# A change to a kernel

A Trainium2 kernel in raw Bass. Each change is traced through the code before it is run; then its result is given, and at the end why.

## The inputs

The reference program's inputs, by name, type and shape:

~~~text
L0_attn_base: bfloat16 [8, 512, 256]
L0_attn_Wq: bfloat16 [256, 256]
L0_attn_bq: bfloat16 [256]
L0_attn_Wk: bfloat16 [256, 256]
L0_attn_bk: bfloat16 [256]
L0_attn_Wv: bfloat16 [256, 256]
L0_attn_bv: bfloat16 [256]
L0_attn_Wo: bfloat16 [256, 256]
L0_attn_bo: bfloat16 [256]
L0_ffn_gate_w: float32 [8, 256]
L0_ffn_gate_b: float32 [8]
L0_ffn_w1: bfloat16 [8, 176, 256]
L0_ffn_w2: bfloat16 [8, 256, 176]
L0_ffn_w3: bfloat16 [8, 176, 256]
L0_ffn_sw1: bfloat16 [176, 256]
L0_ffn_sw2: bfloat16 [256, 176]
L0_ffn_sw3: bfloat16 [176, 256]
L1_attn_W_in: float32 [1280, 256]
L1_attn_W_dt: float32 [512, 128]
L1_attn_b_dt: float32 [512]
L1_attn_conv_w: float32 [512, 1, 4]
L1_attn_conv_b: float32 [512]
L1_attn_A_log: float32 [512, 16]
L1_attn_D_param: float32 [512]
L1_attn_W_out: float32 [256, 512]
L1_ffn_W_fc: float32 [1024, 256]
L1_ffn_W_proj: float32 [256, 1024]
~~~

## The kernel

This version passes the check below. Parts that the changes do not touch are left out, as marked.

~~~python
from contextlib import ExitStack
import concourse.bass as bass
from concourse import mybir
F32 = mybir.dt.float32
BF16 = mybir.dt.bfloat16
ALU = mybir.AluOpType
ACT = mybir.ActivationFunctionType
AX = mybir.AxisListType
P = 128
NBATCH = 8
T = 512
NT = T // P
D = 256
KD = D // P
HEADS = 2
ATTN_SCALE = 0.08837890625
NEXP = 8
INTER = 176
ROUTED = NEXP * INTER
HID = ROUTED + INTER
MCH = (HID + P - 1) // P
RCH = ROUTED // P
LASTM = HID - (MCH - 1) * P
DIN = 512
CT = DIN // P
NST = 16
NXB = 4
Y_LAG = 5
TAPS = 4
FF = 1024
FM = FF // P
GROUP = 64
PER = 64
EPER = 2 * PER
LPER = 3 * PER
BPER = 4 * PER
LN_EPS = 1e-5
F32_EPS = 1.1920929e-07
ZC, XC, BC, CC, DC = 0, 512, 576, 640, 1152
WCOLS = 1280
XE, XB = 3, 4
C_BANK, CONV_BANK, D_BANK = (2, 1, 2, 0), (0, 2, 1, 0), (2, 1, 0, 2)
class Seq:
    def __init__(self, n, reg=None, unit=PER):
        self.n, self.reg, self.par, self.unit = n, reg, n % 2, unit
    def count(self, per, c):
        if self.reg is None:
            return self.n * per + c
        return (self.reg if per == self.unit else self.reg * (per // self.unit)) + (self.n * per + c)
    def moved(self, by):
        return Seq(self.n + by, self.reg, self.unit)
def is_seq(s, n):
    return s.reg is None and s.n == n
def wait(eng, sem, value):
    if not (isinstance(value, int) and value <= 0):
        eng.wait_ge(sem, value)
def counted(eng, value):
    return value if isinstance(value, int) else eng.to_reg(value)
def rounds_norm(site, add=None):
    r = [[("V", (site, "stats"))], [("V", (site, "aggr"))], [("V", (site, "eps"))],
         [("G", (site, "rstd"))], [("V", (site, "shift"))], [("A", (site, "apply"))]]
    if add:
        r.append([(add, (site, "add"))])
    return r
def by_tile(product, site):
    r = [[("P", (product, t))] for t in range(NT)]
    r[2].append(("V", (site, "stats0")))
    return r
def rounds_norm_bf16(site, add=None):
    r = [[("V", (site, "stats"))], [("V", (site, "aggr"))], [("V", (site, "round"))], [("V", (site, "eps16"))],
         [("G", (site, "root"))], [("V", (site, "center"))], [("V", (site, "inverse"))], [("V", (site, "divide"))]]
    if add:
        r.append([(add, (site, "add"))])
    return r
def pipelined(stages, items):
    placed = [(st[2] if len(st) > 2 else d, st[0], st[1]) for d, st in enumerate(stages)]
    depth = max(d for d, _, _ in placed)
    return [[(e, (name, i - d)) for d, e, name in reversed(placed) if 0 <= i - d < items]
            for i in range(items + depth)]
def placed_at(*steps):
    out = [[] for _ in range(1 + max(at for at, _, _ in steps))]
    for at, e, step in steps:
        out[at].append((e, step))
    return out
# ... lines 85 to 157 left out
def gate_rounds():
    r = []
    for i in range(CT):
        r += [[("P", ("z", i))], [("A", ("z_tanh", i))], [("V", ("z_silu", i))]]
        if i > 0:
            r[-3].append(("V", ("gated_y", i - 1)))
    return r
def quant_rounds():
    r = []
    for w in range(2):
        r += [[(e, (n, w))] for e, n in (("S", "load"), ("V", "cast"), ("V", "abs"), ("V", "sum"), ("V", "mean"),
                                         ("V", "clip"), ("V", "above"), ("V", "below"), ("V", "plus"), ("V", "minus"),
                                         ("V", "sign"), ("V", "scale"))]
        for h in range(2):
            r += [[("P", ("turn", 2 * w + h))], [("A", ("turned", 2 * w + h))]]
    return r
EARLY, LATE, BACK, QUANT, GATE = early_rounds(), late_rounds(), back_rounds(), quant_rounds(), gate_rounds()
COST = {
# ... lines 176 to 186 left out
HOP = 4
OWN = 3
def cost(rnd):
    def of(step):
        name = step if isinstance(step, str) else step[1] if isinstance(step[1], str) else step[0]
        return COST.get(name, OWN)
    return HOP + max([OWN] + [sum(of(step) for e, step in rnd if e == engine) for engine in "PAGV"])
def place_of(rounds, step):
    return next(k for k, rnd in enumerate(rounds) if any(st == step for _, st in rnd))
def places(rounds):
    at = {}
    for r in rounds:
        for e, step in r:
            at.setdefault(e, {})[step] = len(at.get(e, {})) + 1
    return at
EARLY_AT, LATE_AT, BACK_AT, QUANT_AT = places(EARLY), places(LATE), places(GATE + BACK), places(QUANT)
assert all(len(at) <= EPER for at in EARLY_AT.values()) and all(len(at) <= LPER for at in LATE_AT.values())
assert all(len(at) <= BPER for at in BACK_AT.values())
EARLY_BANK = {("qk", 0): "x_turned", ("qk", 1): ("qk_out", 0), ("qk", 2): ("qk_out", 1), ("qk", 3): ("qk_out", 2),
# ... lines 206 to 211 left out
def sandwich(nc, base, wqT, bq, wkT, b_k, wvT, bv, woT, bo, gateT, gate_b, w1T, w3T, w2T, winT, wdtT, b_dt,
             conv_w, conv_b, a_log, d_param, woutT, w_fc, w_proj, ident, tri, sel_e, sel_n, out):
    c_rows = nc.dram_tensor("c_rows", [2, CT, P, T], F32).ap()
    ctx = ExitStack()
    with ctx:
        def sb(name, shape, dt=F32):
            return ctx.enter_context(nc.sbuf_tensor(name, shape, dt))
        def sem(name):
            return ctx.enter_context(nc.semaphore(name))
# ... lines 221 to 260 left out
        NC, NDA, NDB, NS, NP = 5, 4, 2, 3, 4
# ... lines 262 to 266 left out
        def view(arena, at, shape, dt=F32):
            n = 1
            for s in shape:
                n *= s
            words = n if dt == F32 else n // 2
            v = arena[:, at:at + words]
            if dt != F32:
                v = v.bitcast(dt)
            if len(shape) == 1:
                return v
            names = "abcd"[:len(shape)]
            return v.rearrange(f"p ({' '.join(names)}) -> p {' '.join(names)}", **dict(zip(names[1:], shape[1:])))
# ... lines 279 to 298 left out
        def d_t(i):
            return view(arena_l, 3584 + T * i if i < 2 else 2560 + T * (i - 2), [T])
# ... lines 301 to 335 left out
        ps_b = ctx.enter_context(nc.psum_tensor("ps_b", [P, 2, T], F32))
        ps_y = ctx.enter_context(nc.psum_tensor("ps_y", [P, T], F32))
        ps_x = ctx.enter_context(nc.psum_tensor("ps_x", [P, 5, T], F32))
        def xb(i):
            return ps_x[:, i, :].bitcast(BF16)
        early = {e: sem(f"early_{n}_done") for e, n in zip("PAVG", ("pe", "act", "dve", "pool"))}
        late = {e: sem(f"late_{n}_done") for e, n in zip("PAVG", ("pe", "act", "dve", "pool"))}
        back = {e: sem(f"back_{n}_done") for e, n in zip("PAVG", ("pe", "act", "dve", "pool"))}
# ... lines 344 to 368 left out
        ready_conv = sem("ready_conv")
        quant = {e: sem(f"quant_{n}_done") for e, n in zip("PAVS", ("pe", "act", "dve", "dma"))}
        ATTN_N, GATE_N, MOE_N, SSM_N = 8, 5, 4, 5
        def ea(s, e, step):
            return s.count(EPER, EARLY_AT[e][step])
        def la(s, e, step):
            return s.count(LPER, LATE_AT[e][step])
        def bk(s, e, step):
            return s.count(BPER, BACK_AT[e][step])
        def slot(s, ct):
            return ct if ct < CT - 1 else CT - 1 + s.par
        def last_inc(at, e, step, ins, sems, per):
            n = len(at[e])
            ins.then_inc(sems[e], per - n + 1 if at[e][step] == n else 1)
        def e_done(e, step, ins):
            last_inc(EARLY_AT, e, step, ins, early, EPER)
        def l_done(e, step, ins):
            last_inc(LATE_AT, e, step, ins, late, LPER)
        def b_done(e, step, ins):
            last_inc(BACK_AT, e, step, ins, back, BPER)
        def parts_of(step):
            return step if isinstance(step, tuple) else (step, 0)
        def norm_stats(site, src, tiles=range(NT)):
            for t in tiles:
                ins = nc.vector.bn_stats(st6[site][:, t, :], src(t))
            return ins
        def norm_aggr(site):
            for t in range(NT):
                ins = nc.vector.bn_aggr(mv[site][:, t, :], st6[site][:, t, :])
            return ins
        def norm_eps(site):
            return nc.vector.tensor_scalar(ve[site][:], mv[site][:, :, 1], LN_EPS, None, ALU.add)
        def norm_rstd(site):
            return nc.gpsimd.tensor_tensor(rs[site][:], ve[site][:], mhalf[:], ALU.pow)
        def norm_shift(site, scale):
            return nc.vector.scalar_tensor_tensor(sh[site][:], mv[site][:, :, 0], -1.0, scale[:], ALU.mult, ALU.mult)
        def norm_apply(site, dst, src, scale):
            for t in range(NT):
                ins = nc.scalar.activation(dst(t), src(t), ACT.Identity, bias=sh[site][:, t:t + 1],
                                           scale=scale[:, t:t + 1])
            return ins
        def turn_bf16(dst_bank, src):
            for k in range(KD):
                for t in range(NT):
                    ins = nc.tensor.transpose(xb(dst_bank)[:, k * T + t * P:k * T + (t + 1) * P],
                                              src[:, t, k * P:(k + 1) * P], idb[:])
            return ins
        def project(dst, lo, n, rhs):
            i = 0
            for part in range(3):
                for k in range(KD):
                    ins = nc.tensor.matmul(dst, win[:, k, part, lo:lo + n], rhs[:, k, :],
                                           start=(i == 0), stop=(i == 5))
                    i += 1
            return ins
        def half_bank(bank, t):
            return ps_x[:, bank, (t % 2) * D:(t % 2 + 1) * D]
# ... lines 426 to 571 left out
        def back_pe(eng, s, step):
            name, i = parts_of(step)
            if name == "z":
                if i > 0:
                    eng.wait_ge(back["V"], bk(s, "V", ("z_silu", i - 1)))
                else:
                    wait(eng, back["A"], s.count(BPER, 0))
                    wait(eng, back["V"], s.count(BPER, 0))
                    if is_seq(s, 0):
                        eng.wait_ge(quant["A"], 4)
                ins = project(ps_x[:, XB, :], ZC + i * P, P, hT[:, s.par])
            elif name == "wout":
# ... lines 584 to 597 left out
            elif name == "fc":
                if i == 0 and is_seq(s, 0):
                    eng.wait_ge(quant["A"], 4)
                eng.wait_ge(back["A"], bk(s, "A", ("f_turned", 1) if i == 0 else ("relu", i - 1)))
                for k in range(KD):
# ... lines 603 to 631 left out
        def sums_at(j):
            n = j - 3
            if not 0 <= n < PER or n % NST == 0:
                return []
            return [n - 1, n] if n % NST == 1 else [n]
# ... lines 637 to 747 left out
        def free_slot(eng, s, ct):
            back_by = 1 if ct < CT - 1 else 2
            wait(eng, y_taken, s.count(PER, NST * (ct + 1) - back_by * PER))
# ... lines 751 to 780 left out
        def scan_act(eng, s, j, part):
            n = j + 1
            if part == 0 and 0 <= n < PER:
                ct, st = n // NST, n % NST
                if st == 0:
                    eng.wait_ge(late["G"], la(s, "G", ("delta", ct)))
                if n == 0 and is_seq(s, 0):
                    eng.wait_ge(ready_in, 1)
                wait(eng, scanned, s.count(PER, n - NDA + 1))
                nc.scalar.activation(decay[:, n % NDA, :], delta[:, slot(s, ct), :], ACT.Exp,
                                     scale=a_neg[:, ct, st:st + 1]).then_inc(decayed, 1)
# ... lines 792 to 795 left out
            def own(prev):
                eng.wait_ge(early["V"], ea(s, "V", prev))
# ... lines 798 to 914 left out
            def own(prev):
                eng.wait_ge(late["V"], la(s, "V", prev))
# ... lines 917 to 995 left out
        def b_psum():
            return ps_x[:, 1, 0:NT * 64].rearrange("p (t a b n) -> p t a b n", t=NT, a=2, b=2)
        def b_part(part):
            return bp[:, :, :, :, part * NST:(part + 1) * NST]
# ... lines 1000 to 1003 left out
            def own(prev):
                eng.wait_ge(back["V"], bk(s, "V", prev))
# ... lines 1006 to 1066 left out
                ct = j // NST
                if j % NST == 0:
                    eng.wait_ge(late["G"], la(s, "G", ("du", ct)))
                eng.wait_ge(b_spread, s.count(PER, j + 1))
                nc.vector.tensor_tensor(ps_b[:, j % NDB, :], du[:, slot(s, ct), :], ps_b[:, j % NDB, :],
                                        ALU.mult).then_inc(driven, 1)
            n = j - (Y_LAG if j < PER else 4)
            if part == 1 and 0 <= n < PER and n % NST == NST - 1:
                ct = n // NST
                eng.wait_ge(reduced, s.count(PER, n + 1))
                nc.vector.scalar_tensor_tensor(u[:, s.par, ct, :], u[:, s.par, ct, :], dpar[:, ct:ct + 1], ps_y[:],
                                               ALU.mult, ALU.add).then_inc(y_taken, NST)
        def scan_pool(eng, s, j, part):
            n = j - 2
            if part == 0 and 0 <= n < PER:
                eng.wait_ge(c_spread[n % 8], s.count(2 * PER, 16 * (n // 8 + 1)))
                wait(eng, reduced, s.count(PER, n + 1 - NP))
                eng.wait_ge(scanned, s.count(PER, n + 1))
                nc.gpsimd.tensor_tensor(prod[:, n % NP, :], state[:, n % NS, :], c_all[:, n % NC, :],
                                        ALU.mult).then_inc(multiplied, 1)
        def early_pool(eng, s, step):
            name, i = parts_of(step)
            tt = nc.gpsimd.tensor_tensor
            if i == "root":
                eng.wait_ge(early["V"], ea(s, "V", (name, "eps16")))
                ins = tt(sd[name][:], vb[name][:], hf4[:], ALU.pow)
            elif name == "gate_root":
                eng.wait_ge(early["V"], ea(s, "V", "gate_sum"))
                ins = tt(g_sc[:], g_sp[:], half[:].rearrange("p (t e) -> p t e", t=NT), ALU.pow)
            e_done("G", step, ins)
        def late_pool(eng, s, step):
            name, i = parts_of(step)
            tt = nc.gpsimd.tensor_tensor
            if i == "rstd":
                eng.wait_ge(late["V"], la(s, "V", (name, "eps")))
                ins = norm_rstd(name)
            elif name == "delta":
                eng.wait_ge(late["V"], la(s, "V", ("d_sum", i)))
                ins = tt(delta[:, slot(s, i), :], du[:, slot(s, i), :], delta[:, slot(s, i), :], ALU.add)
            elif name == "du":
                eng.wait_ge(late["G"], la(s, "G", ("delta", i)))
                eng.wait_ge(late["V"], la(s, "V", ("u", i)))
                ins = tt(du[:, slot(s, i), :], delta[:, slot(s, i), :], u[:, s.par, i, :], ALU.mult)
            l_done("G", step, ins)
        def back_pool(eng, s, step):
            name, i = parts_of(step)
            tt = nc.gpsimd.tensor_tensor
            if i == "rstd":
                eng.wait_ge(back["V"], bk(s, "V", (name, "eps")))
                ins = norm_rstd(name)
            elif name == "w":
                eng.wait_ge(back["A"], bk(s, "A", ("w", "apply")))
                wait(eng, out_stored, s.count(PER, 0))
                ins = tt(x3, x2[:, s.par], tn, ALU.add)
            elif name == "rms":
                eng.wait_ge(back["V"], bk(s, "V", "rms_eps"))
                ins = tt(rms_r[:], rms_e[:], mhalf[:], ALU.pow)
            elif name == "o":
                eng.wait_ge(back["A"], bk(s, "A", ("o", "apply")))
                ins = tt(x3, x3, tn, ALU.add)
            b_done("G", step, ins)
        def seq_rows(ap, s):
            i = s.n if s.reg is None else s.reg + s.n
            return ap[bass.ds(i, 1)].rearrange("o (t p) d -> p (o t) d", p=P)
        def early_sync(eng, s, step):
            if s.reg is None and s.n == NBATCH - 1:
                return
            eng.wait_ge(early["V"], ea(s, "V", "gate_rank"))
            eng.dma_start(x_in[:], seq_rows(base, s.moved(1))).then_inc(x_loaded, PER)
        def late_sync(eng, s, step):
            i = step[1]
            eng.wait_ge(late["A"], la(s, "A", ("c_out", i)))
            if i == 0:
                wait(eng, multiplied, s.count(PER, -PER))
            eng.dma_start(c_rows[s.par, i], cs[:, i % 2, :]).then_inc(c_stored[i % 2], 32)
        def back_sync(eng, s, step):
            eng.wait_ge(back["G"], bk(s, "G", ("o", "add")))
            eng.dma_start(seq_rows(out, s), x3).then_inc(out_stored, PER)
        def scan_sync(eng, s, j, part):
            if part > 0:
                return
            for n in range(NC) if j == -1 else [j + NC - 1] if 1 <= j <= PER - NC else []:
                stored = counted(eng, s.count(PER, PER)) if n == 0 else None
                used = counted(eng, s.count(PER, n - NC + 1 if n >= NC else 0))
                if n == 0:
                    for k in range(2):
                        eng.wait_ge(c_stored[k], stored)
                wait(eng, multiplied, used)
                rows = c_rows[s.par, n // NST].rearrange("(g n o) t -> n g o t", g=8, o=1)[n % NST]
                eng.dma_start(c_all[:, n % NC, :], rows.broadcast_to([8, NST, T])).then_inc(c_spread[n % 8], 16)
        def groups(v):
            return v.rearrange("p (g n) -> p g n", n=GROUP)
        def spread32(v):
            return v[:].rearrange("p (g o) -> p g o", o=1).broadcast_to([P, 32, GROUP])
        def quant_step(e, eng, step):
            name, w = step
            ts, tt = nc.vector.tensor_scalar, nc.vector.tensor_tensor
            def own(prev):
                eng.wait_ge(quant["V"], QUANT_AT["V"][(prev, w)])
            if name == "load":
                if w == 0:
                    src = w_fc.rearrange("(a p) d -> p a d", p=P)
                    dst = st_f.rearrange("p (a d) -> p a d", d=D)
                else:
                    eng.wait_ge(quant["V"], QUANT_AT["V"][("cast", 0)])
                    src = w_proj.rearrange("(a p) d -> p a d", p=P)
                    dst = st_f.rearrange("p (a d) -> p a d", d=FF)
                eng.dma_start(dst, src).then_inc(quant["S"], 16)
                return
            if name == "cast":
                eng.wait_ge(quant["S"], 16 * (w + 1))
                ins = nc.vector.tensor_copy(st_b, st_f)
            elif name == "abs":
                own("cast")
                ins = nc.vector.scalar_tensor_tensor(st_a, st_b, -1.0, st_b, ALU.mult, ALU.max)
            elif name == "sum":
                own("abs")
                ins = nc.vector.tensor_reduce(qsum[:], groups(st_a), AX.X, ALU.add)
            elif name == "mean":
                own("sum")
                ins = ts(qms[:], qsum[:], 1.0 / GROUP, None, ALU.mult)
            elif name == "clip":
                own("mean")
                ins = ts(qsc[:], qms[:], 1e-8, None, ALU.max)
            elif name == "above":
                own("clip")
                ins = ts(qthr[:], qsc[:], 257.0 / 512.0, None, ALU.mult)
            elif name == "below":
                own("above")
                ins = ts(qnth[:], qsc[:], -257.0 / 512.0, None, ALU.mult)
            elif name == "plus":
                own("below")
                ins = tt(groups(st_a), groups(st_b), spread32(qthr), ALU.is_gt)
            elif name == "minus":
                own("plus")
                if w == 1:
                    eng.wait_ge(quant["P"], 2)
                ins = tt(groups(st_q), groups(st_b), spread32(qnth), ALU.is_lt)
            elif name == "sign":
                own("minus")
                ins = tt(st_q, st_a, st_q, ALU.subtract)
            elif name == "scale":
                own("sign")
                ins = tt(groups(st_q), groups(st_q), spread32(qsc), ALU.mult)
            elif name == "turn":
                eng.wait_ge(quant["V"], QUANT_AT["V"][("scale", w // 2)])
                if w > 0:
                    eng.wait_ge(quant["A"], w)
                h = w % 2
                for a in range(8):
                    at = a * D + h * P if w < 2 else h * FF + a * P
                    ins = nc.tensor.transpose(xb(XB)[:, a * P:(a + 1) * P], st_q[:, at:at + P], idb[:])
            elif name == "turned":
                eng.wait_ge(quant["P"], w + 1)
                h = w % 2
                if w < 2:
                    ins = nc.scalar.copy(fcT[:, h, :], xb(XB))
                else:
                    ins = nc.scalar.copy(pjT[:, :, h * P:(h + 1) * P], xb(XB).rearrange("p (m d) -> p m d", m=FM))
            ins.then_inc(quant[e], 1)
        STEPS = range(-1, PER + 4)
        SLOTS = [(j, part, 1.0 if 0 <= j <= PER else 0.25) for j in STEPS for part in range(3)]
        def tagged(kind, s, rounds):
            return [[(kind, s, who, step) for who, step in rnd] for rnd in rounds]
        def in_slots(chain, weights):
            costs = [cost([(who, step) for _, _, who, step in rnd]) for rnd in chain]
            out, k, upto, begin = [[] for _ in weights], 0, weights[0], 0.0
            for rnd, c in zip(chain, costs):
                while begin >= upto and k < len(weights) - 1:
                    k += 1
                    upto += weights[k]
                out[k] += rnd
                begin += c * sum(weights) / sum(costs)
            return out
        def run_steps(e, eng, fns, steps):
            for kind, s, who, step in steps:
                if who == e:
                    if kind == "quant":
                        quant_step(e, eng, step)
                    else:
                        fns[kind](eng, s, step)
        def alone(e, eng, fns, chain, extra=None):
            for k, rnd in enumerate(chain):
                run_steps(e, eng, fns, rnd)
                if extra is not None:
                    extra(k)
        def together(e, eng, fns, *chains):
            weights = [1.0] * max(len(chain) for chain in chains)
            spread = [in_slots(chain, weights) for chain in chains]
            for k in range(len(weights)):
                for slots in spread:
                    run_steps(e, eng, fns, slots[k])
        def iteration(e, eng, fns, s, first=False):
            weights = [w for _, _, w in SLOTS]
            left = NBATCH - 1 - s.n if s.reg is None else 2
            chains = []
            if left >= 1:
                chains.append(in_slots(tagged("late", s.moved(1), LATE), weights))
            if left >= 2:
                chains.append(in_slots(tagged("early", s.moved(2), EARLY), weights))
            before = tagged("quant", None, QUANT) if first else tagged("back", s.moved(-1), BACK)
            chains.append(in_slots(before + tagged("back", s, GATE), weights))
            for k, (j, part, _) in enumerate(SLOTS):
                fns["scan"](eng, s, j, part)
                for slots in chains:
                    run_steps(e, eng, fns, slots[k])
        LOOPED = (NBATCH - 3) // 2
        def program(e, eng, scan_fn, early_fn, late_fn, back_fn, unit=PER, extra=None):
            fns = {"scan": scan_fn, "early": early_fn, "late": late_fn, "back": back_fn}
            alone(e, eng, fns, tagged("early", Seq(0), EARLY), extra)
            together(e, eng, fns, tagged("late", Seq(0), LATE), tagged("early", Seq(1), EARLY))
            iteration(e, eng, fns, Seq(0), first=True)
            with eng.Fori(0, 2 * unit * (LOOPED - 1) + 1, 2 * unit) as reg:
                iteration(e, eng, fns, Seq(1, reg, unit))
                iteration(e, eng, fns, Seq(2, reg, unit))
            for n in range(1 + 2 * LOOPED, NBATCH):
                iteration(e, eng, fns, Seq(n))
            alone(e, eng, fns, tagged("back", Seq(NBATCH - 1), BACK))
        block = ctx.enter_context(nc.Block())
        @block.sync
        def _(sp):
            sp.dma_start(x_in[:], seq_rows(base, Seq(0))).then_inc(x_loaded, PER)
            kp = lambda a: a.rearrange("(k p) n -> p k n", p=P)
            col = lambda a: a.rearrange("(t p) -> p t", p=P)
            with nc.allow_non_contiguous_dma("small columns"):
                sp.dma_start(idf[:], ident).then_inc(w_ident, 16)
                for dst, src in ((wq[:], kp(wqT)), (wk[:], kp(wkT)), (bqk[:, 0, :], col(bq)), (bqk[:, 1, :], col(b_k)),
                                 (wv[:], kp(wvT)), (bvo[:, 0, :], bv.rearrange("(o d) -> o d", o=1).broadcast_to([P, D])),
                                 (wo[:], kp(woT)), (bvo[:, 1, :], bo.rearrange("(o d) -> o d", o=1).broadcast_to([P, D]))):
                    sp.dma_start(dst, src).then_inc(w_attn, 16)
                sp.dma_start(win_f, kp(winT)).then_inc(w_in, 16)
                sp.dma_start(a_in[:], a_log.rearrange("(t p) n -> p t n", p=P)).then_inc(w_in, 16)
                sp.dma_start(b2[:], col(b_dt)).then_inc(w_in, 16)
                for dst, src in ((wg_f[:], kp(gateT)), (gb[:], gate_b.rearrange("(o d) -> o d", o=1).broadcast_to([P, NEXP])),
                                 (triu[:].rearrange("p a b -> p (a b)"), tri.broadcast_to([P, NEXP * NEXP])),
                                 (sel_cw[:], sel_e), (sel_b[:], sel_n.rearrange("p (a b) -> p a b", b=P)[:, :, 0:1])):
                    sp.dma_start(dst, src).then_inc(w_gate, 16)
                for dst, src in ((wdt[:], wdtT), (cw4[:], conv_w.rearrange("(t p) k -> p t k", p=P)), (cb[:], col(conv_b)),
                                 (dpar[:], col(d_param)), (wout[:], woutT.rearrange("(t p) d -> p t d", p=P))):
                    sp.dma_start(dst, src).then_inc(w_ssm, 16)
                for dst, src in ((w1[:], kp(w1T)), (w3[:], kp(w3T)),
                                 (w2[:, 0:MCH - 1, :], w2T[0:(MCH - 1) * P, :].rearrange("(m p) d -> p m d", p=P)),
                                 (w2[0:LASTM, MCH - 1, :], w2T[(MCH - 1) * P:, :])):
                    sp.dma_start(dst, src).then_inc(w_moe, 16)
            program("S", sp, scan_sync, early_sync, late_sync, back_sync, unit=1)
            sp.wait_ge(out_stored, PER * NBATCH)
        @block.tensor
        def _(pe):
            def extra(k):
                if k == place_of(EARLY, "wo_bias"):
                    pe.wait_ge(ready_taps, 1)
                    for ct in range(CT):
                        ins = nc.tensor.transpose(ps_x[:, 0, ct * P:(ct + 1) * P],
                                                  taps[:, ct].rearrange("p s h r -> p (s h r)"), idf[:])
                    ins.then_inc(taps_turned, 1)
            program("P", pe, scan_pe, early_pe, late_pe, back_pe, extra=extra)
        @block.scalar
        def _(act):
            nc.scalar.preload_act_table_set("exp_and_others")
            def extra(k):
                if k == place_of(EARLY, "x_turned"):
                    act.wait_ge(w_in, 48)
                    nc.scalar.activation(a_in[:], a_in[:], ACT.Exp).then_inc(ready_a, 1)
                elif k == place_of(EARLY, "wo_relu"):
                    act.wait_ge(taps_turned, 1)
                    nc.scalar.copy(wconv[:], ps_x[:, 0, :]).then_inc(ready_conv, 1)
            program("A", act, scan_act, early_act, late_act, back_act, extra=extra)
        @block.gpsimd
        def _(pool):
            program("G", pool, scan_pool, early_pool, late_pool, back_pool)
        @block.vector
        def _(dve):
            linked = [0]
            def link(ins):
                linked[0] += 1
                ins.then_inc(prep_link, 1)
                dve.wait_ge(prep_link, linked[0])
            ts, tt, copy = nc.vector.tensor_scalar, nc.vector.tensor_tensor, nc.vector.tensor_copy
            nc.vector.memset(half[:], 0.5)
            nc.vector.memset(mhalf[:], -0.5)
            nc.vector.memset(hf4[:], 0.5)
            begin = place_of(EARLY, ("x", "divide"))
            def prepare(at):
                if at == place_of(EARLY, ("x", "stats")):
                    dve.wait_ge(w_ident, 16)
                    copy(idb[:], idf[:]).then_inc(ready_ident, 1)
                elif at == begin:
                    dve.wait_ge(w_attn, 16 * ATTN_N)
                    link(copy(bqk_f[:], bqk[:]))
                elif at == begin + 2:
                    dve.wait_ge(w_in, 48)
                    for k in range(KD):
                        last = copy(win[:, k, 0, :], win_f[:, k, :])
                    link(last)
                elif at in (begin + 3, begin + 4):
                    k = at - begin - 3
                    link(tt(win_r[:, k, :], win_f[:, k, :], win[:, k, 0, :], ALU.subtract))
                elif at == begin + 5:
                    for k in range(KD):
                        last = copy(win[:, k, 1, :], win_r[:, k, :])
                    link(last)
                elif at in (begin + 6, begin + 7):
                    k = at - begin - 6
                    link(tt(win[:, k, 2, :], win_r[:, k, :], win[:, k, 1, :], ALU.subtract))
                elif at == begin + 9:
                    dve.wait_ge(w_gate, 16 * GATE_N)
                    link(copy(wg[:, :, 0, :], wg_f[:]))
                    link(tt(wg_r[:], wg_f[:], wg[:, :, 0, :], ALU.subtract))
                    link(copy(wg[:, :, 1, :], wg_r[:]))
                    tt(wg[:, :, 2, :], wg_r[:], wg[:, :, 1, :], ALU.subtract).then_inc(ready_gate, 1)
                elif at == begin + 11:
                    dve.wait_ge(ready_a, 1)
                    dve.wait_ge(w_ssm, 16 * SSM_N)
                    ts(a_neg[:], a_in[:], -1.0, None, ALU.mult)
                    ts(cbh[:], cb[:], 0.5, None, ALU.mult)
                    ts(b2[:], b2[:], 2.0, None, ALU.mult).then_inc(ready_in, 1)
                elif at == begin + 13:
                    nc.vector.memset(delta[:, 0, :], 0.0)
                    link(nc.vector.tensor_reduce(mask, idf[:].rearrange("p (b r) -> p r b", r=NST), AX.X, ALU.add))
                    for ct in range(CT):
                        for tap in range(TAPS):
                            last = ts(taps[:, ct, tap, ct % 2, :], mask, cw4[:, ct, tap:tap + 1], None, ALU.mult)
                    last.then_inc(ready_taps, 1)
                elif at == begin + 15:
                    ts(dpar[:], dpar[:], 0.5, None, ALU.mult)
                    flat = wout[:].rearrange("p c d -> p (c d)")
                    ts(flat, flat, 0.5, None, ALU.mult).then_inc(ready_out, 1)
            program("V", dve, scan_dve, early_dve, late_dve, back_dve, extra=prepare)
def kernel(**inputs):
    import numpy as np
    import concourse.bacc as bacc
    from concourse.bass_utils import run_bass_kernel_spmd as run
    i = {k: np.asarray(v) for k, v in inputs.items()}
    t = lambda a: np.ascontiguousarray(a.T)
    bf = i["L0_attn_Wq"].dtype
    rows = np.arange(3 * NEXP)[:, None] % NEXP
    sel_e = (0.5 * (np.arange(ROUTED)[None, :] // INTER == rows)).astype(bf)
    r = np.arange(P)
    one = ((r % 64 % NST)[:, None] == np.arange(NST)[None, :]) & (r % 64 < 3 * NST)[:, None]
    sel_n = np.repeat((0.5 * one).astype(bf), P, axis=1)
    tri = (np.arange(NEXP)[None, :] < np.arange(NEXP)[:, None]).astype(np.float32).reshape(1, -1)
    arrays = {
        "base": i["L0_attn_base"],
        "wqT": t(i["L0_attn_Wq"]), "bq": i["L0_attn_bq"], "wkT": t(i["L0_attn_Wk"]), "bk": i["L0_attn_bk"],
        "wvT": t(i["L0_attn_Wv"]), "bv": i["L0_attn_bv"], "woT": t(i["L0_attn_Wo"]), "bo": i["L0_attn_bo"],
        "gateT": t(i["L0_ffn_gate_w"]), "gate_b": i["L0_ffn_gate_b"],
        "w1T": t(np.concatenate([i["L0_ffn_w1"].reshape(ROUTED, D), i["L0_ffn_sw1"]])),
        "w3T": t(np.concatenate([i["L0_ffn_w3"].reshape(ROUTED, D), i["L0_ffn_sw3"]])),
        "w2T": np.ascontiguousarray(np.concatenate([i["L0_ffn_w2"].transpose(0, 2, 1).reshape(ROUTED, D),
                                                    i["L0_ffn_sw2"].T])),
        "winT": t(i["L1_attn_W_in"]), "wdtT": t(i["L1_attn_W_dt"]), "b_dt": i["L1_attn_b_dt"],
        "conv_w": i["L1_attn_conv_w"].reshape(DIN, TAPS), "conv_b": i["L1_attn_conv_b"],
        "a_log": i["L1_attn_A_log"], "d_param": i["L1_attn_D_param"], "woutT": t(i["L1_attn_W_out"]),
        "w_fc": i["L1_ffn_W_fc"], "w_proj": i["L1_ffn_W_proj"],
        "ident": np.eye(P, dtype=np.float32), "tri": tri, "sel_e": sel_e, "sel_n": sel_n,
    }
    nc = bacc.Bacc("TRN2", target_bir_lowering=False, num_devices=1, dynamic_dma_scratch_size=2048)
    arrays = {f"in_{k}": np.ascontiguousarray(a) for k, a in arrays.items()}
    args = [nc.dram_tensor(k, a.shape, mybir.dt.from_np(a.dtype), kind="ExternalInput").ap() for k, a in arrays.items()]
    args.append(nc.dram_tensor("out_0", (NBATCH, T, D), F32, kind="ExternalOutput").ap())
    sandwich(nc, *args)
    got = run(nc, [arrays], core_ids=[0])
    return got.results[0]["out_0"]
~~~

## The check

Each version is built for the chip and then run in the instruction-level simulator with its race detector on. The run must end, and the outputs must be finite and agree with the reference within bounds. A version can fail by a data race, a semaphore race, a deadlock, NaN or inf, wrong values, a read of memory that it has not written, or a refusal by the build. The simulator fills memory that was never written with NaN and refuses most reads of bytes that still belong to an earlier tile. The race detector takes semaphore waits and drains, with what follows from them, as order. Queue order serves between TensorE's matmuls and transposes, except in the row-tile case below; on another engine it does not order a compute instruction's write after an earlier compute instruction's read, whatever the distance. It also counts as data races, when nothing orders them, two engines on one PSUM bank and 32-partition quadrant, reads included; two matmuls from different row tiles of one tiling mode into one bank and quadrant; and two Pool instructions in which different Q7 cores both read or both write the same 16 partitions, the cores being counted from each operand's start partition. A wait on an engine's compute instruction covers its earlier compute instructions. Most reads of SBUF or PSUM bytes last written under another tensor's name are refused, padding included.

## Change 1, to the kernel above

~~~diff
--- before.py
+++ after.py
@@ -1264,7 +1264,7 @@
                 chains.append(in_slots(tagged("late", s.moved(1), LATE), weights))
             if left >= 2:
                 chains.append(in_slots(tagged("early", s.moved(2), EARLY), weights))
-            before = tagged("quant", None, QUANT) if first else tagged("back", s.moved(-1), BACK)
+            before = [[] for _ in BACK] if first else tagged("back", s.moved(-1), BACK)
             chains.append(in_slots(before + tagged("back", s, GATE), weights))
             for k, (j, part, _) in enumerate(SLOTS):
                 fns["scan"](eng, s, j, part)
@@ -1274,7 +1274,7 @@
         def program(e, eng, scan_fn, early_fn, late_fn, back_fn, unit=PER, extra=None):
             fns = {"scan": scan_fn, "early": early_fn, "late": late_fn, "back": back_fn}
             alone(e, eng, fns, tagged("early", Seq(0), EARLY), extra)
-            together(e, eng, fns, tagged("late", Seq(0), LATE), tagged("early", Seq(1), EARLY))
+            together(e, eng, fns, tagged("late", Seq(0), LATE), tagged("early", Seq(1), EARLY), tagged("quant", None, QUANT))
             iteration(e, eng, fns, Seq(0), first=True)
             with eng.Fori(0, 2 * unit * (LOOPED - 1) + 1, 2 * unit) as reg:
                 iteration(e, eng, fns, Seq(1, reg, unit))
~~~

### Trace

1. The diff, hunk by hunk.
   - Hunk 1, in `iteration`: for `first=True` the prefix `tagged("quant", None, QUANT)` becomes `[[] for _ in BACK]`. It alters the slots of `tagged("back", Seq(0), GATE)`, which touches bank `XB` (4), `hT[:, 0]`, `u[:, 0]`, `back[...]` and probably `y_taken`.
   - Hunk 2, in `program`: the QUANT chain joins `together` with late(0) and early(1). It touches `st_f`, `st_b`, `st_a`, `st_q`, `qsum` to `qnth`, `fcT`, `pjT`, `idb`, bank 4 and `quant[P/A/V/S]`.

2. Does the Python build the lists? `cost([])` is `HOP + max([OWN] + [0,0,0,0])` = 4 + 3 = 7, and `out[k] += []` is harmless. `together(*chains)` takes any number, and `run_steps` sends kind "quant" to `quant_step` before it looks in `fns`. QUANT runs once per engine, so `quant["A"]` still ends at 4 and `quant["V"]` at 22.

3. Does an engine's new order form a cycle in `together`? Every engine walks slots k in the same order, with late, early, quant inside a slot. QUANT's waits name only `quant` semaphores: load(0) none, cast(0) S>=16, load(1) V>=1 (cast 0), cast(1) S>=32, turn(0) V of scale(0), turned(0) P>=1, turn(1) A>=1, minus(1) P>=2, turned(3) P>=4. Each setter is in an earlier QUANT round, and SP pauses at load(1) only for cast(0), issued in a round before it. No cycle comes from these.

4. Does GATE(0) now come too early? DVE raises `y_taken` itself in the scan, so a gated_y step ahead of it would hang DVE. Chunk 0 has n=15 at j=20, chunk 1 n=31 at j=36, chunk 2 n=47 at j=52. GATE has 12 rounds, with gated_y 0, 1, 2 in rounds 3, 6, 9. Weights: 65 steps of 3 plus 4 steps of 0.75 give 198. Chunk 2 is taken by about 53/66 = 0.80.

5. The prefix is 7B for B rounds of BACK. With gate cost G, round 9 starts near (7B + 0.75G)/(7B + G). At G = 144 a share of 0.80 needs about B >= 6. `back_rounds` is left out, but BACK contains wout, two norms of six or seven rounds, rms steps and fc with relu over eight tiles, so B is well beyond 20. At B = 30 round 9 starts at 318/354 = 0.90, round 6 at 0.80 and round 3 at 0.69, against needs of 0.80, 0.56 and 0.32. The order of DVE's queue holds on this estimate.

6. Do GATE(0) and fc(0) still wait for the quant result? `eng.wait_ge(quant["A"], 4)` stays in z 0, which PE issues before fc 0. It orders z's write of bank 4 after the last `turned` read, so there is no PSUM conflict between quant and gate.

7. Is bank 4 free during `together`? QUANT formerly ran beside late(1) and early(2), which use the same step code as late(0) and early(1). Printed late banks are 0, 1, 2 (`C_BANK`, `CONV_BANK`, `D_BANK`, `b_psum` bank 1), with early's constant `XE` at 3. `taps` transposes use bank 0 in early(0). Most of the late and early bodies are left out; nothing printed puts them in bank 4.

8. load(0) carries no wait. What protected it? Before, SP had passed early_sync(1) and late_sync(0). Now SP has passed only early_sync(0), with `early["V"]` at gate_rank of sequence 0. `st_f` is a view in a left-out arena; the lines that define `win_f` and `mask` are left out too. DVE's reads of `win_f` end at begin+7 and of `mask` at begin+13; round begin is the x norm's divide. gate_rank comes after attention and the gate norm, so the wait covers those reads. PE's `taps` reads come before ACT's wo_relu extra, whose successors feed the gate. The preparation users are therefore ordered.

9. Could the stages overlap something live only in `together`? Late(0) and late(1) differ by parity (`hT`, `u`, slot 3 or 4). Parity 0 data was live during the old QUANT as well, for scan(0) and GATE(0), and parity 1 was being written. An arena used by late or early would have clashed with late(1) or early(2), unless an unseen `is_seq` wait closed it. Those declarations are left out, so this remains unproved.

10. Same-engine reuse inside QUANT: cast(1) rewrites `st_b` after minus(0) read it, but sign(0) waited on minus(0). minus(1) rewrites `st_q` after P>=2. `idb` was written in early(0), and PE's early transposes depend on it before any turn. These orders do not depend on the move.

11. Weighing: no printed line yields a failure. The riskiest new access is load(0) into `st_f`, covered by `eng.wait_ge(early["V"], ea(s, "V", "gate_rank"))`; next is gated_y's position, which the padded prefix keeps late. The forecast is a pass, with a data race over hidden arena views as the main remaining risk.

Verdict before the run: it passes the check (chance of passing: 70 in 100).

### Result

The version passed the check. It also gave the right result on a Trainium2 chip.

## Why change 1 passed

A near version deadlocked:

~~~text
DeadlockException: Deadlock detected!
simulate(): machine quiescent with 17 timeline(s) still parked — deadlock:
  Core 0: DVE waits for an instruction of its own.
  The program has branches, so an instruction said to be still to come may never run.
  Core 0: DVE is stuck at I-13122 (TensorTensor, kernel.py:1037): y_taken (Sem122) is 0 and must be >= 16. DVE I-13179 (TensorScalarPtr, kernel.py:1077) would add 16, but comes 33 instructions after this wait, on the same engine; 23 more instructions would add to it.
  Core 0: ACT is stuck at I-
~~~

From that version to this one:

~~~diff
--- before.py
+++ after.py
@@ -1265,5 +1265,5 @@
             if left >= 2:
                 chains.append(in_slots(tagged("early", s.moved(2), EARLY), weights))
-            before = [] if first else tagged("back", s.moved(-1), BACK)
+            before = [[] for _ in BACK] if first else tagged("back", s.moved(-1), BACK)
             chains.append(in_slots(before + tagged("back", s, GATE), weights))
             for k, (j, part, _) in enumerate(SLOTS):
~~~

The easiest place to break is the position of sequence 0's GATE chain against the scan. `gated_y` 0, 1 and 2 sit in GATE rounds 3, 6 and 9 and need `y_taken`, which DVE itself raises by `NST` (16) at j = 20, 36 and 52, part 1. DVE runs in program order, so a wait placed ahead of its own increment never ends.

`in_slots` stretches whatever chain it gets over all slots, a total weight of 198. With QUANT moved out, `before = [[] for _ in BACK] if first` keeps the delay: each empty round costs `HOP + OWN` = 7, so GATE starts late.

The near version had `before = []`. GATE alone then fills the iteration. If its rounds cost about the same, round 3 starts near 49.5 of 198, about j = 16, before j = 20. The message shows this: DVE stuck at a TensorTensor with `y_taken` 0, needing 16, while I-13179, which would add 16, comes 33 instructions later on DVE. The deciding rule, in-order issue on one engine, shows in the code and message.

The moved QUANT keeps its own semaphore chain, and `z` 0 still has `eng.wait_ge(quant["A"], 4)` before writing bank 4. The arena views of `st_f` are left out; the pass vouches for them in the simulator, and the separate chip run gave the right result.

The trace in hindsight. The forecast was right. Steps 4 and 5 decided it: they found the self-wait on `y_taken` and the empty prefix as what keeps GATE late, which the near version's deadlock confirms. Recounted: rounds 3, 6, 9; j = 20, 36, 52; weight 198; 7 per empty round; 22 DVE increments and 4 from ACT in QUANT. Step 8 has one false detail: DVE's reads of `win_f` end at begin+4, and what it reads at begin+5 to begin+7 is `win_r`; the conclusion is unaffected, since the true end is earlier. Step 5 rested on an assumed GATE cost of 144 and assumed lengths for BACK, since `COST` and `back_rounds` are left out. Steps 7, 8 and 9 rested on unseen bank uses, arena views and the early order. The result settles for this build that `gated_y` falls late enough and that no overlap of `st_f` or bank 4 was reported.

To carry over. When work is taken out of a chain that is spread over slots by cost, check where the remaining steps land: a step that waits on a semaphore its own engine raises in the same loop must still come after that increment.
